# A change to a kernel

A Trainium2 kernel in raw Bass. Each change is traced through the code before it is run; then its result is given, and at the end why.

## The inputs

The reference program's inputs, by name, type and shape:

~~~text
x: float32 [1250, 1024]
src: int32 [20000]
dst: int32 [20000]
L0_gnn_rms_w: float32 [1024]
L0_gnn_W_down: float32 [1024, 256]
L0_gnn_Wl: float32 [256, 256]
L0_gnn_Wr: float32 [256, 256]
L0_gnn_att: float32 [4, 64]
L0_gnn_W_up: float32 [256, 1024]
L0_ffn_w_gate: float32 [352, 1024]
L0_ffn_w_up: float32 [352, 1024]
L0_ffn_w_down: float32 [1024, 352]
~~~

## The kernel

This version passes the check below. Parts that the changes do not touch are left out, as marked.

~~~python
from contextlib import ExitStack
import concourse.bass as bass
from concourse import mybir
N, IN, HID, H, D = 1250, 1024, 256, 4, 64
E, INTER, FP4 = 20000, 352, 16
P = 128
NB = 10
BN = N // NB
TILES = -(-E // P)
STEPS = TILES + NB - 1
PAIRS = STEPS // 2
PADDED = STEPS + 4
FOURS = -(-STEPS // 4)
KC = IN // P
CH = 2 * BN
# ... lines 16 to 21 stand in the diff
EXT = 2 * H + 1
BIG = 1e30
FAR = 5000.0
RING = 4
UP_BANKS = ((3, 4), (1, 2))
DOWN_BANKS = (0, 3)
SPLIT = 112
QCOLS = (P, P, INTER - 2 * P)
MAGIC = 1.5 * 2.0 ** 22
class Chain:
    def __init__(self, engine, semaphore):
        self.engine, self.semaphore, self.base, self.k = engine, semaphore, 0, 0
    def link(self, instruction):
        instruction.then_inc(self.semaphore, 1)
        self.k += 1
        self.engine.wait_ge(self.semaphore, self.base + self.k)
    def enter(self, index, each):
        self.before, self.each = self.base + self.k, each
        self.base, self.k = self.before + index * each, 0
# ... lines 41 to 43 left out
def gnn_ffn(nc, x, xT, src, dst, rms, w_down, w_lr, att, w_up, f_gu, f_down, out, xl_table, gu_table, dn_table):
    fp32, bf16, i32 = mybir.dt.float32, mybir.dt.bfloat16, mybir.dt.int32
    ALU, ACT, AX = mybir.AluOpType, mybir.ActivationFunctionType, mybir.AxisListType
    ctx = ExitStack()
    with ctx:
        def sb(name, shape, dt=fp32):
# ... lines 50 to 57 stand in the diff
            def take(self, *shape, parts=P):
                size = 1
                for n in shape:
# ... lines 61 to 67 stand in the diff
                return view.rearrange(f"p ({' '.join(names)}) -> p {' '.join(names)}",
                                      **{c: n for c, n in zip(names[1:], shape[1:])})
        c0 = Cursor()
        xT_sb = c0.take(KC, N)
        x_rows = c0.take(NB, IN, parts=BN)
        wd_sb = c0.take(KC, HID)
        wlr_sb = c0.take(2, W2)
# ... lines 75 to 98 stand in the diff
        f_y = c1.take(IN, parts=BN)
        f_v = c1.take(IN, parts=BN)
# ... lines 101 to 112 left out
        xr_all = sb("xr_all", [P, NB * PARTS * HID // 2])
        xr_parts = xr_all[0:BN, :].bitcast(bf16).rearrange("p (b a f) -> p b a f", b=NB, a=PARTS)
# ... lines 115 to 127 stand in the diff
        att_row = sb("att_row", [P, HID])
        rms_sb = sb("rms_sb", [P, KC])
        idx = sb("idx", [P, STEPS], i32)
        rel = sb("rel", [P, PADDED])
# ... lines 132 to 138 stand in the diff
        act_msg = sb("act_msg", [P, 2, W2])
        q_max = sb("q_max", [P, NQ])
# ... lines 141 to 146 left out
        r_y = sb("r_y", [BN, NB])
        r_t = sb("r_t", [BN, NB])
        r_half = sb("r_half", [BN, NB])
        neg_mean = sb("neg_mean", [BN, NB])
        shift = neg_mean
        extras = xr_all[:, 0:STEPS * EXT].rearrange("p (s e) -> p s e", e=EXT)
        seg_last = sb("seg_last", [PAIRS, 256])
        node_ext = sb("node_ext", [BN, NB, EXT])
# ... lines 155 to 160 stand in the diff
        thresholds = ty[:, 0:16]
        below = ty[:, 16:32]
        last_block = ty[:, 32:34]
        tile_end = ty[:, 34:36]
# ... lines 165 to 178 stand in the diff
        m_bwd = xp[:, 1024:2048].rearrange("p (h e) -> p h e", h=H)
        m_e = xp[:, 2048:3072].rearrange("p (h e) -> p h e", h=H)
# ... lines 181 to 189 left out
        edges_in, params_in, xT_in, x_in, lr_in, att_in = (
            sem(n) for n in ("edges_in", "params_in", "xT_in", "x_in", "lr_in", "att_in"))
        edges_blank, iotas_done, ones_done, idents_done = (
            sem(n) for n in ("edges_blank", "iotas_done", "ones_done", "idents_done"))
        dve_own = sem("dve_own")
        passed_ready, tile_no_ready, chosen_ready, step_edges_ready, tables_ready = (
# ... lines 196 to 213 stand in the diff
        shifted, exp_in, exp_done, weighted_ready, step_summed = (
            sem(n) for n in ("shifted", "exp_in", "exp_done", "weighted_ready", "step_summed"))
        zeros_done = sem("zeros_done")
        wu_in, weights_back, x_back = sem("wu_in"), sem("weights_back"), sem("x_back")
# ... lines 218 to 222 left out
        gu_ready, gate_read, gu_used, h_rounding_in, h_exact, hq_ready, hq_turned, hq_copied = (
            sem(n) for n in ("gu_ready", "gate_read", "gu_used", "h_rounding_in", "h_exact", "hq_ready", "hq_turned",
                             "hq_copied"))
        down_ready, out_ready, out_stored = sem("down_ready"), sem("out_ready"), sem("out_stored")
# ... lines 227 to 235 stand in the diff
                n = gu_rows(t)
                sp.dma_start(gu_t[:, :, t * P:t * P + n], q_turned[:, :, 0:n]).then_inc(wq_stored, 16)
            else:
                at = (t - FP4_TILES) * 2 * P
                sp.dma_start(dn_table[0:2 * P, at:at + 2 * P].rearrange("(c p) n -> p c n", p=P),
                             q_turned[:, 0:4, :].rearrange("p (c j) n -> p c (j n)", c=2)).then_inc(wq_stored, 16)
                sp.dma_start(dn_table[2 * P:INTER, at:at + 2 * P],
                             q_turned[0:QCOLS[2], 4:6, :].rearrange("p j n -> p (j n)")).then_inc(wq_stored, 16)
        @block.sync
        def _(sp):
            sp.wait_ge(edges_blank, 1)
            for t, edges in enumerate((src, dst)):
                full = E // P - P
                sp.dma_start(edge_i[:, t, 0, :], edges[0:P * P].rearrange("(p e) -> p e", p=P)).then_inc(edges_in, 16)
                sp.dma_start(edge_i[0:full, t, 1, :],
                             edges[P * P:(P + full) * P].rearrange("(p e) -> p e", p=full)).then_inc(edges_in, 16)
                sp.dma_start(edge_i[full:full + 1, t, 1, 0:E % P],
# ... lines 253 to 283 stand in the diff
            sp.dma_start(x1[SPLIT:BN], xv[SPLIT:BN]).then_inc(x_back, 16)
            sp.dma_start(wu_sb, w_up.rearrange("(c p) f -> p c f", p=P)).then_inc(wu_in, 16)
            sp.wait_ge(wq_stored, 16 * WQ_STORES)
            sp.dma_start(gu_sb, gu_table.rearrange("(c p) n -> p c n", p=P)).then_inc(weights_back, 16)
            sp.dma_start(dn_sb[:, 0:2, :], dn_table[0:2 * P].rearrange("(c p) n -> p c n", p=P)).then_inc(weights_back, 16)
# ... lines 289 to 296 left out
        def _(pool):
            nc.gpsimd.iota(count_i[:, :], pattern=[[1, STEPS]], base=0, channel_multiplier=0).then_inc(iotas_done, 1)
            nc.gpsimd.iota(part_i[:, :], pattern=[[P, 2]], base=0, channel_multiplier=1).then_inc(iotas_done, 1)
            nc.gpsimd.iota(slide_i[:, :], pattern=[[1, P + 3]], base=-1, channel_multiplier=-1).then_inc(iotas_done, 1)
            pool.wait_ge(var_ready, 2)
# ... lines 302 to 310 stand in the diff
                    out=gathered[:, s, :], out_offset=None, in_=xl_table[:, :],
                    in_offset=bass.IndirectOffsetOnAxis(ap=idx[:, s:s + 1], axis=0),
# ... lines 313 to 316 left out
        def _(act):
            def exact_below(v, w, t):
                act.wait_ge(q_exact_in, t)
                nc.scalar.activation(w, v, ACT.Copy, scale=1.0 - 2.0 ** -24).then_inc(q_exact, 1)
            def turned_out(t):
                for half in range(2):
                    act.wait_ge(wq_turned, 2 * t + half + 1)
                    if t and half == 0:
                        act.wait_ge(wq_stored, 16 * (t if t <= FP4_TILES else FP4_TILES + 2 * (t - FP4_TILES)))
                    if t < FP4_TILES:
                        n = gu_rows(t)
                        nc.scalar.activation(
                            q_turned[:, 4 * half:4 * half + 4, 0:n],
                            bank[6 + half][:, :].rearrange("p (c n) -> p c n", c=4)[:, :, 0:n], ACT.Copy).then_inc(wq_copied, 1)
                    elif half == 0:
                        nc.scalar.activation(q_turned[:, 0:4, :], bank[6][:, :].rearrange("p (c n) -> p c n", c=4),
                                             ACT.Copy).then_inc(wq_copied, 1)
                    else:
                        nc.scalar.activation(q_turned[0:QCOLS[2], 4:6, :],
                                             bank[7][0:QCOLS[2], 0:2 * P].rearrange("p (c n) -> p c n", c=2),
                                             ACT.Copy).then_inc(wq_copied, 1)
            act.wait_ge(c_ready, 1)
# ... lines 339 to 361 stand in the diff
                                     ACT.Copy).then_inc(onehotT_copied, 1)
            def leaky(g, slot):
                act.wait_ge(msg_added, g + 1)
                nc.scalar.activation(act_msg[:, slot, :], msg[:, slot, :], ACT.Relu, scale=0.8).then_inc(act_ready, 1)
# ... lines 366 to 384 left out
            for n in range(3):
                act.wait_ge(pairs_ready, n + 1)
                if n < 2:
                    nc.scalar.activation(m_e[:, 2 * n:2 * n + 2, :], bank[n][0:PAIRS, :].rearrange("p (h e) -> p h e", h=2),
                                         ACT.Copy).then_inc(pairs_copied, 1)
                else:
# ... lines 391 to 397 stand in the diff
                    act.wait_ge(up_ready, 2 * b - 2)
                nc.scalar.activation(attendedT[:, slot, :, :],
                                     bank[(0, 7)[slot]][:, 0:2 * BN].rearrange("p (c n) -> p c n", c=2),
                                     ACT.Copy).then_inc(attended_copied, 1)
# ... lines 402 to 460 left out
        def _(dve):
# ... lines 462 to 514 left out
            def quantise(y, v, w, m, q, n, width, rounding, exact, count):
                blocks = width // FP4
                def b3(a):
                    return a.rearrange("p (g e) -> p g e", e=FP4)
                def per_block(a):
                    return a[0:n, 0:blocks].unsqueeze(2).broadcast_to([n, blocks, FP4])
                link(nc.vector.tensor_reduce(q_max[0:n, 0:blocks], b3(y), AX.X, ALU.max, apply_absolute_value=True))
                link(nc.vector.tensor_scalar(q_scale[0:n, 0:blocks], q_max[0:n, 0:blocks], 1.0 / 6.0, 1e-12, ALU.mult, ALU.max))
                link(nc.vector.reciprocal(q_max[0:n, 0:blocks], q_scale[0:n, 0:blocks]))
                nc.vector.tensor_tensor(b3(v), b3(y), per_block(q_max), ALU.mult).then_inc(rounding, 1)
                dve.wait_ge(rounding, count)
                link(nc.vector.tensor_scalar(m.bitcast(i32), v.bitcast(i32), 0x7F800000, None, ALU.bitwise_and))
                link(nc.vector.tensor_scalar(m, m, 1.0, MAGIC, ALU.max, ALU.mult))
                dve.wait_ge(exact, count)
                link(nc.vector.tensor_scalar(w.bitcast(i32), w.bitcast(i32), 1, None, ALU.bitwise_or))
                link(nc.vector.tensor_tensor(w, w, m, ALU.add))
# ... lines 531 to 544 stand in the diff
                    link(nc.vector.bn_stats(stats[:, half, :], x_rows[:, b, half * 512:half * 512 + 512]))
                link(nc.vector.bn_aggr(mean_var[:, b, :], stats[:, :, :].rearrange("p a b -> p (a b)")))
            nc.vector.tensor_scalar(r_a[:, :], mean_var[:, :, 1], 1.0 + 1e-6, 1e-11, ALU.mult, ALU.add).then_inc(var_ready, 1)
            nc.vector.tensor_scalar(neg_mean[:, :], mean_var[:, :, 0], -1.0, None, ALU.mult).then_inc(var_ready, 1)
# ... lines 549 to 551 left out
            link(nc.vector.tensor_scalar(r_t[:, :], r_t[:, :], -0.5, 1.5, ALU.mult, ALU.add))
            link(nc.vector.tensor_tensor(r_y[:, :], r_y[:, :], r_t[:, :], ALU.mult))
# ... lines 554 to 583 stand in the diff
                                                   rel[:, bass.ds(2 * g + u, 1)], None, ALU.is_equal)
                done.then_inc(onehot_ready, 1)
            def add_source(g, slot, turn):
# ... lines 587 to 604 stand in the diff
                dve.wait_ge(dve_weighed, g + 1)
                nc.vector.tensor_reduce(score[:, bass.ds(2 * g, 2), :],
                                        act_msg[:, slot, :].rearrange("p (u h d) -> p u h d", u=2, h=H),
                                        AX.X, ALU.add).then_inc(att_done, 1)
# ... lines 609 to 625 left out
            dve.wait_ge(act_ready, PAIRS - 2)
            add_source(PAIRS - 1, 0, 16 * ((PAIRS + 1) // 2))
# ... lines 628 to 635 stand in the diff
            nc.vector.tensor_copy(carry[:, 1:2], seg_pair[:, 255:256]).then_inc(ends_ready, 1)
# ... lines 637 to 679 left out
            dve.wait_ge(max_turned, 1)
# ... lines 681 to 691 stand in the diff
            def weigh_source(g, slot):
# ... lines 693 to 713 stand in the diff
            link(nc.vector.tensor_copy(node_ext[:, :, :], sums))
            own_p = self_rest
            link(nc.vector.tensor_tensor(own_p[:, :, :], node_ext[:, :, H:2 * H],
                                         node_ext[:, :, 2 * H:EXT].broadcast_to([BN, NB, H]), ALU.subtract))
            link(nc.vector.tensor_scalar(own_p[:, :, :], own_p[:, :, :], 1.0, None, ALU.add))
# ... lines 719 to 727 stand in the diff
                                               bank[n][0:BN, :].rearrange("p (b f) -> p b f", b=2), ALU.add)
# ... lines 729 to 804 left out
        def _(pe):
# ... lines 806 to 812 left out
            for t in range(2):
                at = bank[7][:, (t + 1) * STEPS:(t + 2) * STEPS]
                mm(at, edge_f[:, t, 0, :], chosen[:, 0, :], start=True, stop=False)
                last = mm(at, edge_f[0:TILES - P, t, 1, :], chosen[0:TILES - P, 1, :], start=False, stop=True)
            last.then_inc(step_edges_ready, 1)
            pe.wait_ge(wd_ready, 1)
            for half in range(2):
                for k in range(KC):
                    last = mm(bank[4][:, half:half + 1], wd_sb[:, k, half * P:half * P + P], ones[:, 0:1],
                              start=(k == 0), stop=(k == KC - 1))
            last.then_inc(c_ready, 1)
            pe.wait_ge(c_copied, 1)
            pe.wait_ge(lr_in, 16)
# ... lines 826 to 851 stand in the diff
                    for k in range(KC):
                        last = mm(bank[half][:, 0:CH], wd_sb[:, k, half * P:half * P + P],
                                  xT_sb[:, k, bass.ds(c * CH, CH)], start=(k == 0), stop=(k == KC - 1))
# ... lines 855 to 865 stand in the diff
                    last = nc.tensor.transpose(bank[slot][0:BN, u * P // 2:(u + 1) * P // 2].bitcast(bf16),
                                               onehot[:, slot, u, :], ident_bf[:, :])
                last.then_inc(onehotT_ready, 1)
            def target_rows(g, slot, blocks):
                pe.wait_ge(onehotT_copied, g + 1)
                for u in range(2):
                    for a in range(PARTS):
# ... lines 873 to 881 stand in the diff
                return [nc.s_assert_within((word >> (4 * j)) & 15, min_val=0, max_val=NB - 1,
                                           skip_runtime_bounds_check_because="a digit is the number of a block")
                        for j in range(digits_read)]
# ... lines 885 to 887 left out
            blocks = blocks_of(0)
# ... lines 889 to 892 left out
            with pe.Fori(0, (PAIRS - 3) // 2) as i:
                blocks = blocks_of(i + 1)
                for u in range(2):
                    g, slot = 2 * i + 2 + u, u
# ... lines 897 to 908 stand in the diff
                    for u in range(2):
                        last = nc.tensor.transpose(bank[n][0:PAIRS, h * 256 + u * P:h * 256 + u * P + P],
                                                   pairs[:, u, 2 * n + h, :], ident)
                last.then_inc(pairs_ready, 1)
            for u in range(2):
                last = nc.tensor.transpose(bank[2][0:PAIRS, u * P:u * P + P],
# ... lines 915 to 934 left out
            for u in range(2):
                last = nc.tensor.transpose(bank[2][:, u * PAIRS:(u + 1) * PAIRS], seg_last[:, u * P:(u + 1) * P], small)
            last.then_inc(max_turned, 1)
            pe.wait_ge(zeros_done, 1)
            for n in range(6):
                mm(bank[n][:, :], zeros[0:1, 0:P], zeros[0:1, :], start=True, stop=True)
            def sum_step(g, slot, blocks):
# ... lines 942 to 957 stand in the diff
                    last = nc.tensor.transpose(bank[(0, 7)[slot]][:, c * BN:(c + 1) * BN],
                                               attended[:, slot, c * P:(c + 1) * P],
                                               ident[0:BN, 0:BN])
                last.then_inc(attended_turned, 1)
            def project_up(b, slot):
# ... lines 963 to 965 left out
                for half in range(2):
                    for c in range(2):
                        last = mm(bank[UP_BANKS[slot][half]][0:BN, :], attendedT[:, slot, c, :],
# ... lines 969 to 1034 left out
def kernel(x, src, dst, L0_gnn_rms_w, L0_gnn_W_down, L0_gnn_Wl, L0_gnn_Wr, L0_gnn_att, L0_gnn_W_up,
# ... lines 1036 to 1054 left out
    nc = bacc.Bacc("TRN2", target_bir_lowering=False, num_devices=1)
    args = [nc.dram_tensor(name, a.shape, mybir.dt.from_np(a.dtype), kind="ExternalInput").ap()
# ... lines 1057 to 1063 stand in the diff
    result = run_bass_kernel_spmd(nc, [arrays], core_ids=[0])
    return result.results[0]["out"]
~~~

## The check

Each version is built for the chip and then run in the instruction-level simulator with its race detector on. The run must end, and the outputs must be finite and agree with the reference within bounds. A version can fail by a data race, a semaphore race, a deadlock, NaN or inf, wrong values, a read of memory that it has not written, or a refusal by the build. The simulator fills memory that was never written with NaN and refuses most reads of bytes that still belong to an earlier tile.

## Change 1, to the kernel above

~~~diff
--- before.py
+++ after.py
@@ -16,6 +16,7 @@
 CHUNKS = N // CH
 PARTS = 3
 W2 = 2 * HID
+ROW = HID + H
 GU = 2 * INTER
 NQ = IN // FP4
 NQH = INTER // FP4
@@ -50,8 +51,8 @@
             return ctx.enter_context(nc.sbuf_tensor(name, shape, dt))
         def sem(name):
             return ctx.enter_context(nc.semaphore(name))
-        arena = sb("arena", [P, STEPS * HID])
-        gathered = arena[:, :].rearrange("p (s f) -> p s f", f=HID)
+        arena = sb("arena", [P, STEPS * ROW])
+        gathered = arena[:, :].rearrange("p (s f) -> p s f", f=ROW)
         class Cursor:
             def __init__(self, at=0):
                 self.at = at
@@ -61,7 +62,7 @@
                     size *= n
                 view = arena[0:parts, self.at:self.at + size]
                 self.at += size
-                assert self.at <= STEPS * HID
+                assert self.at <= STEPS * ROW
                 if len(shape) == 1:
                     return view
                 names = "abcd"[:len(shape)]
@@ -75,24 +76,30 @@
         hT = c0.take(2, CH)
         cT = c0.take(2, BN)
         cW = c0.take(W2, parts=BN)
-        centred = c0.take(2, W2, parts=BN)
+        centred = c0.take(W2, parts=BN)
         xr_sb = c0.take(NB, HID, parts=BN)
         rest = c0.take(2, HID, parts=BN)
         self_sum = c0.take(2, HID, parts=BN)
-        xl_sb = c0.take(NB, HID, parts=BN)
-        q_in = c0.take(IN)
+        weighed_l = c0.take(2, HID, parts=BN)
+        xl_sb = c0.take(NB, ROW, parts=BN)
+        count_i = c0.take(STEPS).bitcast(i32)
+        slide_i = c0.take(P + 3).bitcast(i32)
+        QUANTISER_AT = STEPS * ROW - 6 * IN - KC * P
+        assert c0.at <= QUANTISER_AT
+        c0 = Cursor(QUANTISER_AT)
+        q_in = c0.take(2, IN)
         q_v = c0.take(IN)
         q_w = c0.take(IN)
         q_m = c0.take(IN)
         q_out = c0.take(IN)
         q_turned = c0.take(KC, P)
         c1 = Cursor()
-        xl_back = c1.take(NB, HID, parts=BN)
+        xl_back = c1.take(NB, ROW, parts=BN)
         gu_sb = c1.take(KC, GU)
         dn_sb = c1.take(3, IN)
         wu_sb = c1.take(2, IN)
         x1 = c1.take(NB, IN, parts=BN)
-        BACK_STEPS = -(-c1.at // HID)
+        BACK_STEPS = -(-c1.at // ROW)
         merged = c1.take(NB, HID, parts=BN)
         attended = c1.take(2, HID, parts=BN)
         attendedT = c1.take(2, 2, BN)
@@ -115,13 +122,11 @@
         self_parts = sb("self_parts", [BN, NB, PARTS, H], bf16)
         self_score = sb("self_score", [BN, NB, H])
         self_rest = sb("self_rest", [BN, NB, H])
-        count_i = c0.take(STEPS).bitcast(i32)
         count_row = sb("count_row", [P, STEPS])
         count_bf = sb("count_bf", [P, P], bf16)
         part_i = sb("part_i", [P, 2], i32)
         part_no = sb("part_no", [P, 2])
         ones = sb("ones", [P, P])
-        slide_i = c0.take(P + 3).bitcast(i32)
         slide = sb("slide", [P, P + 3])
         ident = slide[:, 1:P + 1]
         ident_bf = sb("ident_bf", [P, P], bf16)
@@ -132,7 +137,6 @@
         four_blocks = sb("four_blocks", [1, FOURS], i32)
         seg = sb("seg", [P, STEPS])
         score = sb("score", [P, STEPS, H])
-        dst_self = sb("dst_self", [P, STEPS, H])
         onehot = sb("onehot", [P, 2, 2, BN], bf16)
         onehotT = sb("onehotT", [BN, 2, 2, P], bf16)
         msg = sb("msg", [P, 2, W2])
@@ -155,6 +159,7 @@
         psum = ctx.enter_context(nc.psum_tensor("psum", [P, 8, 512], fp32))
         bank = [psum[:, n, :] for n in range(8)]
         sum_at = psum[:, 0:5, :].rearrange("p a b -> p (a b)")
+        self_at = psum[:, 4:6, :].rearrange("p a b -> p (a b)")
         edge_i = msg[:, 0, :].bitcast(i32).rearrange("p (t g e) -> p t g e", t=2, g=2)
         edge_f = msg[:, 1, :].rearrange("p (t g e) -> p t g e", t=2, g=2)
         ty = act_msg[:, :, :].rearrange("p a b -> p (a b)")
@@ -165,14 +170,13 @@
         passed = ty[:, 40:40 + 2 * STEPS].rearrange("p (g s) -> p g s", g=2)
         tile_no = ty[:, 400:400 + STEPS]
         chosen = ty[:, 600:600 + 2 * STEPS].rearrange("p (g s) -> p g s", g=2)
-        weighted = msg
-        wide_onehot = ty[:, 0:4 * BN].rearrange("p (s u n) -> p s u n", s=2, u=2)
-        zeros = ty[:, 500:1012]
+        wide_onehot = ty[:, 0:8 * BN].rearrange("p (s u n) -> p s u n", s=4, u=2)
+        zeros = msg[:, 0, :]
         digits = ty[0:1, 600:600 + 4 * FOURS]
         digit = digits.rearrange("p (n j) -> p j n", j=4)
         four = ty[0:1, 800:800 + FOURS]
-        inside = dst_self[:, :, 0]
-        inside2 = dst_self[:, :, 1]
+        inside = ty[:, 40:40 + STEPS]
+        inside2 = ty[:, 40 + STEPS:40 + 2 * STEPS]
         xp = xr_all[0:PAIRS, :]
         assert NB * PARTS * HID // 2 >= 3 * H * 256
         m_fwd = xp[:, 0:1024].rearrange("p (h e) -> p h e", h=H)
@@ -196,18 +200,19 @@
             sem(n) for n in ("passed_ready", "tile_no_ready", "chosen_ready", "step_edges_ready", "tables_ready"))
         wd_ready, c_ready, c_copied, cw_ready, cw_copied = (
             sem(n) for n in ("wd_ready", "c_ready", "c_copied", "cw_ready", "cw_copied"))
-        var_ready, power_ready, h_ready, h_copied, lr_ready, centred_ready, lr_scaled, split_done = (
+        var_ready, power_ready, h_ready, h_copied, lr_ready, centred_ready, split_done = (
             sem(n) for n in ("var_ready", "power_ready", "h_ready", "h_copied", "lr_ready", "centred_ready",
-                             "lr_scaled", "split_done"))
+                             "split_done"))
         xl_stored, xl_in = sem("xl_stored"), sem("xl_in")
-        wq_in, wq_ready, wq_turned, wq_copied, wq_stored = (
-            sem(n) for n in ("wq_in", "wq_ready", "wq_turned", "wq_copied", "wq_stored"))
+        wq_in = [sem(f"wq_in{r}") for r in range(2)]
+        wq_ready, wq_turned, wq_copied, wq_stored = (
+            sem(n) for n in ("wq_ready", "wq_turned", "wq_copied", "wq_stored"))
         q_exact_in, q_exact = sem("q_exact_in"), sem("q_exact")
         gathered_in = [sem(f"gathered_in{r}") for r in range(RING)]
-        dve_weighed, leaked = sem("dve_weighed"), sem("leaked")
-        onehot_ready, onehotT_ready, onehotT_copied, xr_ready, msg_added, selfs_read, act_ready, att_done = (
+        dve_weighed = sem("dve_weighed")
+        onehot_ready, onehotT_ready, onehotT_copied, xr_ready, msg_added, act_ready, att_done = (
             sem(n) for n in ("onehot_ready", "onehotT_ready", "onehotT_copied", "xr_ready", "msg_added",
-                             "selfs_read", "act_ready", "att_done"))
+                             "act_ready", "att_done"))
         scores_ready, pairs_ready, pairs_copied, ends_ready, ends_turned, runs_ready, runs_turned, max_ready, max_turned = (
             sem(n) for n in ("scores_ready", "pairs_ready", "pairs_copied", "ends_ready", "ends_turned",
                              "runs_ready", "runs_turned", "max_ready", "max_turned"))
@@ -227,9 +232,17 @@
         block = ctx.enter_context(nc.Block())
         FP4_TILES = 6
         DN_TILES = 4
+        EARLY_TILES = 3
         def gu_rows(t):
             return P if t < 5 else GU - 5 * P
         WQ_STORES = FP4_TILES + 2 * DN_TILES
+        def load_weights(sp, t):
+            if t < FP4_TILES:
+                n = gu_rows(t)
+                sp.dma_start(q_in[0:n, t % 2, :], f_gu[t * P:t * P + n, :]).then_inc(wq_in[t % 2], 16)
+            else:
+                sp.dma_start(q_in[:, t % 2, 0:2 * INTER].rearrange("p (j i) -> p j i", j=2),
+                             f_down.rearrange("(t j p) i -> t p j i", j=2, p=P)[t - FP4_TILES]).then_inc(wq_in[t % 2], 16)
         def store_quantised(sp, t, gu_t):
             sp.wait_ge(wq_copied, 2 * (t + 1))
             if t < FP4_TILES:
@@ -253,31 +266,27 @@
                              edges[(P + full) * P:E].rearrange("(p e) -> p e", p=1)).then_inc(edges_in, 16)
             sp.dma_start(wd_sb, w_down.rearrange("(c p) f -> p c f", p=P)).then_inc(params_in, 16)
             sp.dma_start(rms_sb[:, :], rms).then_inc(params_in, 16)
+            for t in range(2):
+                load_weights(sp, t)
             sp.dma_start(xT_sb, xT.rearrange("(c p) n -> p c n", p=P)).then_inc(xT_in, 16)
             sp.dma_start(wlr_sb, w_lr.rearrange("(c p) f -> p c f", p=P)).then_inc(lr_in, 16)
             xv = x.rearrange("(b p) f -> p b f", p=BN)
             sp.dma_start(x_rows[0:SPLIT], xv[0:SPLIT]).then_inc(x_in, 16)
             sp.dma_start(x_rows[SPLIT:BN], xv[SPLIT:BN]).then_inc(x_in, 16)
             sp.dma_start(att_row[:, :], att.partition_broadcast(P)).then_inc(att_in, 16)
-            dn_v = f_down.rearrange("(t j p) i -> t p j i", j=2, p=P)
-            gu_t = gu_table.rearrange("(c p) n -> p c n", p=P)
-            for t in range(FP4_TILES + DN_TILES):
-                if t:
-                    sp.wait_ge(q_exact_in, t)
-                if t < FP4_TILES:
-                    n = gu_rows(t)
-                    sp.dma_start(q_in[0:n], f_gu[t * P:t * P + n, :]).then_inc(wq_in, 16)
-                else:
-                    sp.dma_start(q_in[:, 0:2 * INTER].rearrange("p (j i) -> p j i", j=2),
-                                 dn_v[t - FP4_TILES]).then_inc(wq_in, 16)
-                if t:
-                    store_quantised(sp, t - 1, gu_t)
-            store_quantised(sp, FP4_TILES + DN_TILES - 1, gu_t)
-            sp.wait_ge(lr_scaled, 2 * NB)
+            def quantise_tiles(tiles):
+                for t in tiles:
+                    store_quantised(sp, t, gu_table.rearrange("(c p) n -> p c n", p=P))
+                    if t + 2 < FP4_TILES + DN_TILES:
+                        sp.wait_ge(q_exact_in, t + 1)
+                        load_weights(sp, t + 2)
+            quantise_tiles(range(EARLY_TILES))
+            sp.wait_ge(split_done, CHUNKS)
             tv = xl_table.rearrange("(b p) f -> p b f", p=BN)
             sp.dma_start(tv[0:SPLIT], xl_sb[0:SPLIT, :, :]).then_inc(xl_stored, 16)
             sp.dma_start(tv[SPLIT:BN], xl_sb[SPLIT:BN, :, :]).then_inc(xl_stored, 16)
-            sp.wait_ge(weighted_ready, BACK_STEPS // 2)
+            quantise_tiles(range(EARLY_TILES, FP4_TILES + DN_TILES))
+            sp.wait_ge(step_summed, -(-BACK_STEPS // 2))
             sp.dma_start(xl_back[0:SPLIT], tv[0:SPLIT]).then_inc(xl_in, 16)
             sp.dma_start(xl_back[SPLIT:BN], tv[SPLIT:BN]).then_inc(xl_in, 16)
             sp.dma_start(x1[0:SPLIT], xv[0:SPLIT]).then_inc(x_back, 16)
@@ -302,9 +311,10 @@
             nc.gpsimd.tensor_tensor(r_y[:, :], r_a[:, :], r_half[:, :], ALU.pow).then_inc(power_ready, 1)
             pool.wait_ge(xl_stored, 32)
             pool.wait_ge(tables_ready, 1)
-            pool.wait_ge(split_done, CHUNKS)
-            pool.wait_ge(wq_stored, 16 * WQ_STORES)
+            pool.wait_ge(split_done, CHUNKS + 1)
             for s in range(STEPS):
+                if s == QUANTISER_AT // ROW:
+                    pool.wait_ge(wq_stored, 16 * WQ_STORES)
                 if s >= RING:
                     pool.wait_ge(gathered_in[s % RING], 16 * (s // RING))
                 nc.gpsimd.indirect_dma_start(
@@ -339,23 +349,18 @@
             nc.scalar.activation(cT, bank[4][:, 0:2].unsqueeze(2).broadcast_to([P, 2, BN]), ACT.Copy).then_inc(c_copied, 1)
             act.wait_ge(cw_ready, 1)
             nc.scalar.activation(cW, bank[5][0:BN, :], ACT.Copy).then_inc(cw_copied, 1)
-            for t in range(FP4_TILES + DN_TILES):
-                n = gu_rows(t) if t < FP4_TILES else P
-                w = IN if t < FP4_TILES else 2 * INTER
-                exact_below(q_v[0:n, 0:w], q_w[0:n, 0:w], t + 1)
-                turned_out(t)
+            def quantise_tiles(tiles):
+                for t in tiles:
+                    n = gu_rows(t) if t < FP4_TILES else P
+                    w = IN if t < FP4_TILES else 2 * INTER
+                    exact_below(q_v[0:n, 0:w], q_w[0:n, 0:w], t + 1)
+                    turned_out(t)
+            quantise_tiles(range(EARLY_TILES))
             with act.Fori(0, CHUNKS) as c:
                 for half in range(2):
                     act.wait_ge(h_ready, 2 * c + half + 1)
                     nc.scalar.activation(hT[:, half, :], bank[half][:, 0:CH], ACT.Copy).then_inc(h_copied, 1)
-                for u in range(2):
-                    act.wait_ge(centred_ready, 2 * c + u + 3)
-                    nc.scalar.activation(xl_sb[:, bass.ds(2 * c + u, 1), :].rearrange("p a f -> p (a f)"),
-                                         centred[:, u, 0:HID], ACT.Copy,
-                                         scale=r_y[:, bass.ds(2 * c + u, 1)]).then_inc(lr_scaled, 1)
-                    nc.scalar.activation(xr_sb[:, bass.ds(2 * c + u, 1), :].rearrange("p a f -> p (a f)"),
-                                         centred[:, u, HID:W2], ACT.Copy,
-                                         scale=r_y[:, bass.ds(2 * c + u, 1)]).then_inc(lr_scaled, 1)
+            quantise_tiles(range(EARLY_TILES, FP4_TILES + DN_TILES))
             def onehots_out(g, slot):
                 nc.scalar.activation(onehotT[:, slot, :, :],
                                      bank[slot][0:BN, 0:P].bitcast(bf16).rearrange("p (u e) -> p u e", u=2),
@@ -391,7 +396,7 @@
                     nc.scalar.activation(seg_pair, bank[2][0:PAIRS, 0:2 * P], ACT.Copy).then_inc(pairs_copied, 1)
             act.wait_ge(exp_in, 1)
             nc.scalar.activation(extras[:, :, 0:H], score[:, :, :], ACT.Exp).then_inc(exp_done, 1)
-            nc.scalar.activation(extras[:, :, H:2 * H], dst_self[:, :, :], ACT.Exp, scale=-1.0).then_inc(exp_done, 1)
+            nc.scalar.activation(extras[:, :, H:2 * H], extras[:, :, H:2 * H], ACT.Exp, scale=-1.0).then_inc(exp_done, 1)
             def attended_out(b, slot):
                 act.wait_ge(attended_turned, b + 1)
                 if not isinstance(b, int):
@@ -531,14 +536,16 @@
                 link(nc.vector.tensor_tensor(w, w, m, ALU.subtract))
                 return nc.vector.tensor_tensor(b3(q), b3(w), per_block(q_scale), ALU.mult)
             Q_LINKS = 8
-            for t in range(FP4_TILES + DN_TILES):
-                n = gu_rows(t) if t < FP4_TILES else P
-                w = IN if t < FP4_TILES else 2 * INTER
-                dve.wait_ge(wq_in, 16 * (t + 1))
-                if t:
-                    dve.wait_ge(wq_turned, 2 * t)
-                quantise(q_in[0:n, 0:w], q_v[0:n, 0:w], q_w[0:n, 0:w], q_m[0:n, 0:w], q_out[0:n, 0:w],
-                         n, w, q_exact_in, q_exact, t + 1).then_inc(wq_ready, 1)
+            def quantise_tiles(tiles):
+                for t in tiles:
+                    n = gu_rows(t) if t < FP4_TILES else P
+                    w = IN if t < FP4_TILES else 2 * INTER
+                    dve.wait_ge(wq_in[t % 2], 16 * (t // 2 + 1))
+                    if t:
+                        dve.wait_ge(wq_turned, 2 * t)
+                    quantise(q_in[0:n, t % 2, 0:w], q_v[0:n, 0:w], q_w[0:n, 0:w], q_m[0:n, 0:w], q_out[0:n, 0:w],
+                             n, w, q_exact_in, q_exact, t + 1).then_inc(wq_ready, 1)
+            quantise_tiles(range(EARLY_TILES))
             dve.wait_ge(x_in, 32)
             for b in range(NB):
                 for half in range(2):
@@ -554,30 +561,42 @@
             dve.wait_ge(cw_copied, 1)
             dve.wait_ge(att_in, 16)
             with dve.Fori(0, CHUNKS) as c:
-                own.enter(c, 8)
-                for u in range(2):
+                own.enter(c, 14)
+                for u in range(2):
+                    block_u = bass.ds(2 * c + u, 1)
                     dve.wait_ge(lr_ready, 2 * c + u + 1)
-                    nc.vector.scalar_tensor_tensor(centred[:, u, :], cW, neg_mean[:, bass.ds(2 * c + u, 1)],
-                                                   bank[2 + u][0:BN, :], ALU.mult, ALU.add).then_inc(centred_ready, 1)
-                dve.wait_ge(lr_scaled, 4 * c + 4)
+                    nc.vector.scalar_tensor_tensor(centred, cW, neg_mean[:, block_u], bank[2 + u][0:BN, :], ALU.mult,
+                                                   ALU.add).then_inc(centred_ready, 1)
+                    dve.wait_ge(centred_ready, 2 * c + u + 3)
+                    link(nc.vector.tensor_scalar(xl_sb[:, block_u, 0:HID].rearrange("p a f -> p (a f)"), centred[:, 0:HID],
+                                                 r_y[:, block_u], None, ALU.mult))
+                    link(nc.vector.tensor_scalar(xr_sb[:, block_u, :].rearrange("p a f -> p (a f)"), centred[:, HID:W2],
+                                                 r_y[:, block_u], None, ALU.mult))
                 two = bass.ds(2 * c, 2)
+                xl_two = xl_sb[:, two, 0:HID]
+                att_two = att_row[0:BN, :].unsqueeze(1).broadcast_to([BN, 2, HID])
+                link(nc.vector.scalar_tensor_tensor(weighed_l, xl_two, 0.2, att_two, ALU.mult, ALU.mult))
+                link(nc.vector.tensor_reduce(xl_sb[:, two, HID:ROW], weighed_l.rearrange("p u (h d) -> p u h d", h=H),
+                                             AX.X, ALU.add))
+                link(nc.vector.tensor_tensor(self_sum, xl_two, xr_sb[:, two, :], ALU.add))
+                link(nc.vector.tensor_scalar(self_sum, self_sum, 0.8, 0.0, ALU.mult, ALU.max))
+                link(nc.vector.tensor_tensor(self_sum, self_sum, att_two, ALU.mult))
+                link(nc.vector.tensor_reduce(self_score[:, two, :], self_sum.rearrange("p u (h d) -> p u h d", h=H), AX.X,
+                                             ALU.add))
                 link(nc.vector.tensor_copy(xr_parts[:, two, 0, :], xr_sb[:, two, :]))
                 link(nc.vector.tensor_tensor(rest, xr_sb[:, two, :], xr_parts[:, two, 0, :], ALU.subtract))
                 link(nc.vector.tensor_copy(xr_parts[:, two, 1, :], rest))
                 link(nc.vector.tensor_tensor(rest, rest, xr_parts[:, two, 1, :], ALU.subtract))
-                link(nc.vector.tensor_copy(xr_parts[:, two, 2, :], rest))
-                link(nc.vector.tensor_tensor(self_sum, xl_sb[:, two, :], xr_sb[:, two, :], ALU.add))
-                link(nc.vector.scalar_tensor_tensor(self_sum, self_sum, 0.2, self_sum, ALU.mult, ALU.max))
-                link(nc.vector.tensor_tensor(self_sum, self_sum, att_row[0:BN, :].unsqueeze(1).broadcast_to([BN, 2, HID]), ALU.mult))
-                nc.vector.tensor_reduce(self_score[:, two, :], self_sum.rearrange("p u (h d) -> p u h d", h=H), AX.X,
-                                        ALU.add).then_inc(split_done, 1)
+                nc.vector.tensor_copy(xr_parts[:, two, 2, :], rest).then_inc(split_done, 1)
                 dve.wait_ge(split_done, c + 1)
             own.leave(CHUNKS)
+            link(nc.vector.tensor_tensor(self_score[:, :, :], self_score[:, :, :], xl_sb[:, :, HID:ROW], ALU.add))
             link(nc.vector.tensor_copy(self_parts[:, :, 0, :], self_score[:, :, :]))
             link(nc.vector.tensor_tensor(self_rest[:, :, :], self_score[:, :, :], self_parts[:, :, 0, :], ALU.subtract))
             link(nc.vector.tensor_copy(self_parts[:, :, 1, :], self_rest[:, :, :]))
             link(nc.vector.tensor_tensor(self_rest[:, :, :], self_rest[:, :, :], self_parts[:, :, 1, :], ALU.subtract))
             nc.vector.tensor_copy(self_parts[:, :, 2, :], self_rest[:, :, :]).then_inc(split_done, 1)
+            quantise_tiles(range(EARLY_TILES, FP4_TILES + DN_TILES))
             def onehots(g, slot):
                 for u in range(2):
                     done = nc.vector.tensor_scalar(onehot[:, slot, u, :], count_bf[:, 0:BN],
@@ -587,18 +606,11 @@
                 dve.wait_ge(xr_ready, g + 1)
                 for u in range(2):
                     dve.wait_ge(gathered_in[(2 * slot + u) % RING], turn)
-                nc.vector.tensor_tensor(msg[:, slot, :], bank[2 + slot][:, :],
-                                        gathered[:, bass.ds(2 * g, 2), :].rearrange("p u f -> p (u f)"),
-                                        ALU.add).then_inc(msg_added, 1)
-                nc.vector.tensor_reduce(
-                    dst_self[:, bass.ds(2 * g, 2), :],
-                    bank[4 + slot][:, 0:2 * PARTS * H].rearrange("p (u a h) -> p u h a", u=2, a=PARTS),
-                    AX.X, ALU.add).then_inc(selfs_read, 1)
+                nc.vector.tensor_tensor(msg[:, slot, :].rearrange("p (u f) -> p u f", u=2),
+                                        bank[2 + slot][:, :].rearrange("p (u f) -> p u f", u=2),
+                                        gathered[:, bass.ds(2 * g, 2), 0:HID], ALU.add).then_inc(msg_added, 1)
             def weigh(g, slot):
                 dve.wait_ge(act_ready, g + 1)
-                nc.vector.scalar_tensor_tensor(act_msg[:, slot, :], msg[:, slot, :], 0.2, act_msg[:, slot, :], ALU.mult,
-                                               ALU.add).then_inc(leaked, 1)
-                dve.wait_ge(leaked, g + 1)
                 nc.vector.tensor_tensor(act_msg[:, slot, :].rearrange("p (u f) -> p u f", u=2),
                                         act_msg[:, slot, :].rearrange("p (u f) -> p u f", u=2),
                                         att_row[:, :].unsqueeze(1).broadcast_to([P, 2, HID]), ALU.mult).then_inc(dve_weighed, 1)
@@ -628,8 +640,13 @@
             weigh(PAIRS - 2, 1)
             weigh(PAIRS - 1, 0)
             dve.wait_ge(att_done, PAIRS)
-            dve.wait_ge(selfs_read, PAIRS)
-            nc.vector.tensor_tensor(score[:, :, :], score[:, :, :], dst_self[:, :, :], ALU.subtract).then_inc(scores_ready, 1)
+            link(nc.vector.tensor_tensor(score[:, :, :], score[:, :, :], gathered[:, :, HID:ROW], ALU.add))
+            dve.wait_ge(xr_ready, PAIRS)
+            in_bank = bank[4].shape[-1] // H
+            for n, (first, last) in enumerate(((0, in_bank), (in_bank, STEPS))):
+                nc.vector.tensor_tensor(score[:, first:last, :], score[:, first:last, :],
+                                        bank[4 + n][:, 0:(last - first) * H].rearrange("p (s h) -> p s h", h=H),
+                                        ALU.subtract).then_inc(scores_ready, 1)
             dve.wait_ge(pairs_copied, 3)
             link(nc.vector.tensor_tensor(same_l[:, 1:], seg_pair[:, 1:], seg_pair[:, 0:255], ALU.is_equal))
             nc.vector.tensor_copy(carry[:, 0:1], seg_pair[:, 0:1])
@@ -681,11 +698,11 @@
             for n in range(2):
                 for h in range(2):
                     link(nc.vector.tensor_copy(
-                        dst_self[:, :, 2 * n + h].rearrange("p (q u) -> p u q", u=2),
+                        extras[:, :, H + 2 * n + h].rearrange("p (q u) -> p u q", u=2),
                         bank[n][:, h * STEPS:(h + 1) * STEPS].rearrange("p (u q) -> p u q", u=2)))
             link(nc.vector.tensor_copy(extras[:, :, 2 * H].rearrange("p (q u) -> p u q", u=2),
                                        bank[2][:, 0:STEPS].rearrange("p (u q) -> p u q", u=2)))
-            nc.vector.tensor_tensor(score[:, :, :], score[:, :, :], dst_self[:, :, :], ALU.subtract).then_inc(exp_in, 1)
+            nc.vector.tensor_tensor(score[:, :, :], score[:, :, :], extras[:, :, H:2 * H], ALU.subtract).then_inc(exp_in, 1)
             dve.wait_ge(exp_done, 2)
             nc.vector.tensor_tensor(extras[:, :, H:2 * H], extras[:, :, H:2 * H],
                                     extras[:, :, 2 * H:EXT].broadcast_to([P, STEPS, H]), ALU.mult).then_inc(shifted, 1)
@@ -693,21 +710,21 @@
                 for u in range(2):
                     nc.vector.tensor_scalar(wide_onehot[:, slot, u, :], count_row[:, 0:BN],
                                             rel[:, bass.ds(2 * g + u, 1)], None, ALU.is_equal)
+                rows = gathered[:, bass.ds(2 * g, 2), 0:HID].rearrange("p u (h d) -> p u h d", h=H)
                 nc.vector.tensor_tensor(
-                    weighted[:, slot, :].rearrange("p (u h d) -> p u h d", u=2, h=H),
-                    gathered[:, bass.ds(2 * g, 2), :].rearrange("p u (h d) -> p u h d", h=H),
-                    extras[:, bass.ds(2 * g, 2), 0:H].unsqueeze(3).broadcast_to([P, 2, H, D]),
+                    rows, rows, extras[:, bass.ds(2 * g, 2), 0:H].unsqueeze(3).broadcast_to([P, 2, H, D]),
                     ALU.mult).then_inc(weighted_ready, 1)
             dve.wait_ge(shifted, 1)
             nc.vector.memset(zeros[0:1, :], 0.0).then_inc(zeros_done, 1)
-            weigh_source(0, 0)
-            weigh_source(1, 1)
-            with dve.Fori(0, (PAIRS - 3) // 2) as i:
-                for u in range(2):
-                    dve.wait_ge(step_summed, 2 * i + u + 1)
-                    weigh_source(2 * i + 2 + u, u)
-            dve.wait_ge(step_summed, PAIRS - 2)
-            weigh_source(PAIRS - 1, 0)
+            for g in range(4):
+                weigh_source(g, g)
+            with dve.Fori(0, PAIRS // 4 - 1) as i:
+                for u in range(4):
+                    dve.wait_ge(step_summed, 4 * i + u + 1)
+                    weigh_source(4 * i + 4 + u, u)
+            for g in range(PAIRS - PAIRS % 4, PAIRS):
+                dve.wait_ge(step_summed, g - 3)
+                weigh_source(g, g % 4)
             dve.wait_ge(step_summed, PAIRS)
             dve.wait_ge(xl_in, 32)
             sums = bank[5][0:BN, 0:NB * EXT].rearrange("p (b e) -> p b e", e=EXT)
@@ -719,9 +736,9 @@
             link(nc.vector.tensor_tensor(self_score[:, :, :], node_ext[:, :, 0:H], own_p[:, :, :], ALU.add))
             link(nc.vector.tensor_scalar(self_score[:, :, :], self_score[:, :, :], 1e-16, None, ALU.add))
             link(nc.vector.reciprocal(self_score[:, :, :], self_score[:, :, :]))
-            link(nc.vector.tensor_tensor(merged.rearrange("p b (h d) -> p (b h) d", h=H),
-                                         xl_back.rearrange("p b (h d) -> p (b h) d", h=H),
-                                         own_p[:, :, :].rearrange("p b h -> p (b h)").unsqueeze(2).broadcast_to([BN, NB * H, D]),
+            link(nc.vector.tensor_tensor(merged.rearrange("p b (h d) -> p b h d", h=H),
+                                         xl_back[:, :, 0:HID].rearrange("p b (h d) -> p b h d", h=H),
+                                         own_p[:, :, :].unsqueeze(3).broadcast_to([BN, NB, H, D]),
                                          ALU.mult))
             for n in range(NB // 2):
                 done = nc.vector.tensor_tensor(merged[:, 2 * n:2 * n + 2, :], merged[:, 2 * n:2 * n + 2, :],
@@ -826,26 +843,28 @@
             for half in range(2):
                 last = mm(bank[5][0:BN, :], cT[:, half, :], wlr_sb[:, half, :], start=(half == 0), stop=(half == 1))
             last.then_inc(cw_ready, 1)
+            def turn_weights(tiles):
+                for t in tiles:
+                    pe.wait_ge(wq_ready, t + 1)
+                    for half in range(2):
+                        if t:
+                            pe.wait_ge(wq_copied, 2 * (t - 1) + half + 1)
+                        if t < FP4_TILES:
+                            n = gu_rows(t)
+                            for c in range(4):
+                                k = 4 * half + c
+                                last = nc.tensor.transpose(bank[6 + half][:, c * P:c * P + n], q_out[0:n, k * P:k * P + P],
+                                                           ident[0:n, 0:n])
+                        else:
+                            for k in range(2) if half == 0 else (2,):
+                                for j in range(2):
+                                    c = 2 * k + j if half == 0 else j
+                                    last = nc.tensor.transpose(
+                                        bank[6 + half][0:QCOLS[k], c * P:c * P + P],
+                                        q_out[:, j * INTER + k * P:j * INTER + k * P + QCOLS[k]], ident)
+                        last.then_inc(wq_turned, 1)
             pe.wait_ge(tables_ready, 1)
-            for t in range(FP4_TILES + DN_TILES):
-                pe.wait_ge(wq_ready, t + 1)
-                for half in range(2):
-                    if t:
-                        pe.wait_ge(wq_copied, 2 * (t - 1) + half + 1)
-                    if t < FP4_TILES:
-                        n = gu_rows(t)
-                        for c in range(4):
-                            k = 4 * half + c
-                            last = nc.tensor.transpose(bank[6 + half][:, c * P:c * P + n], q_out[0:n, k * P:k * P + P],
-                                                       ident[0:n, 0:n])
-                    else:
-                        for k in range(2) if half == 0 else (2,):
-                            for j in range(2):
-                                c = 2 * k + j if half == 0 else j
-                                last = nc.tensor.transpose(
-                                    bank[6 + half][0:QCOLS[k], c * P:c * P + P],
-                                    q_out[:, j * INTER + k * P:j * INTER + k * P + QCOLS[k]], ident)
-                    last.then_inc(wq_turned, 1)
+            turn_weights(range(EARLY_TILES))
             pe.wait_ge(xT_in, 16)
             with pe.Fori(0, CHUNKS) as c:
                 for half in range(2):
@@ -855,11 +874,12 @@
                     last.then_inc(h_ready, 1)
                 pe.wait_ge(h_copied, 2 * c + 2)
                 for u in range(2):
-                    pe.wait_ge(centred_ready, 2 * c + 2)
+                    pe.wait_ge(centred_ready, 2 * c + u + 1)
                     for half in range(2):
                         last = mm(bank[2 + u][0:BN, :], hT[:, half, u * BN:u * BN + BN], wlr_sb[:, half, :],
                                   start=(half == 0), stop=(half == 1))
                     last.then_inc(lr_ready, 1)
+            turn_weights(range(EARLY_TILES, FP4_TILES + DN_TILES))
             def turn_onehots(g, slot):
                 pe.wait_ge(onehot_ready, g + 1)
                 for u in range(2):
@@ -873,9 +893,10 @@
                         mm(bank[2 + slot][:, u * HID:(u + 1) * HID], onehotT[:, slot, u, :],
                            xr_parts[:, bass.ds(blocks[u], 1), a, :].rearrange("p a f -> p (a f)"),
                            start=(a == 0), stop=(a == PARTS - 1))
-                    last = mm(bank[4 + slot][:, u * PARTS * H:(u + 1) * PARTS * H], onehotT[:, slot, u, :],
-                              self_parts[:, bass.ds(blocks[u], 1), :, :].rearrange("p a b h -> p (a b h)"),
-                              start=True, stop=True)
+                    for a in range(PARTS):
+                        last = mm(self_at[:, bass.ds((2 * g + u) * H, H)], onehotT[:, slot, u, :],
+                                  self_parts[:, bass.ds(blocks[u], 1), a, :].rearrange("p a h -> p (a h)"),
+                                  start=(a == 0), stop=(a == PARTS - 1))
                 last.then_inc(xr_ready, 1)
             def blocks_of(n, digits_read=4):
                 word = pe.value_load(four_blocks[0:1, bass.ds(n, 1)], min_val=0, max_val=0x9999)
@@ -897,12 +918,10 @@
                     pe.wait_ge(onehotT_copied, g)
                     turn_onehots(g + 1, 1 - slot)
                     pe.wait_ge(msg_added, g - 1)
-                    pe.wait_ge(selfs_read, g - 1)
                     target_rows(g, slot, blocks[2 * u:2 * u + 2])
             pe.wait_ge(msg_added, PAIRS - 2)
-            pe.wait_ge(selfs_read, PAIRS - 2)
             target_rows(PAIRS - 1, 0, blocks_of(FOURS - 1, 2))
-            pe.wait_ge(scores_ready, 1)
+            pe.wait_ge(scores_ready, 2)
             pairs = score[:, :, :].rearrange("p (q u) h -> p u h q", u=2)
             for n in range(2):
                 for h in range(2):
@@ -942,16 +961,19 @@
                 pe.wait_ge(weighted_ready, g + 1)
                 for u in range(2):
                     mm(sum_at[0:BN, bass.ds(blocks[u] * HID, HID)], wide_onehot[:, slot, u, :],
-                              weighted[:, slot, u * HID:(u + 1) * HID], start=False, stop=True, skip_group_check=True)
+                       gathered[:, bass.ds(2 * g + u, 1), 0:HID].rearrange("p a f -> p (a f)"),
+                       start=False, stop=True, skip_group_check=True)
                     last = mm(bank[5][0:BN, bass.ds(blocks[u] * EXT, EXT)], wide_onehot[:, slot, u, :],
                               extras[:, bass.ds(2 * g + u, 1), :].rearrange("p a e -> p (a e)"),
                               start=False, stop=True, skip_group_check=True)
                 last.then_inc(step_summed, 1)
-            with pe.Fori(0, (PAIRS - 1) // 2) as i:
-                blocks = blocks_of(i)
-                for u in range(2):
-                    sum_step(2 * i + u, u, blocks[2 * u:2 * u + 2])
-            sum_step(PAIRS - 1, 0, blocks_of(FOURS - 1, 2))
+            with pe.Fori(0, PAIRS // 4) as i:
+                blocks = blocks_of(2 * i) + blocks_of(2 * i + 1)
+                for u in range(4):
+                    sum_step(4 * i + u, u, blocks[2 * u:2 * u + 2])
+            blocks = blocks_of(FOURS - 2) + blocks_of(FOURS - 1, 2)
+            for g in range(PAIRS - PAIRS % 4, PAIRS):
+                sum_step(g, g % 4, blocks[2 * (g % 4):2 * (g % 4) + 2])
             def turn_attended(b, slot):
                 pe.wait_ge(attended_ready, b + 1)
                 for c in range(2):
@@ -1057,7 +1079,7 @@
             for name, a in arrays.items()]
     fp32 = mybir.dt.float32
     out = nc.dram_tensor("out", (N, IN), fp32, kind="ExternalOutput").ap()
-    xl_table = nc.dram_tensor("xl_table", (N, HID), fp32, kind="Internal").ap()
+    xl_table = nc.dram_tensor("xl_table", (N, ROW), fp32, kind="Internal").ap()
     gu_table = nc.dram_tensor("gu_table", (IN, GU), fp32, kind="Internal").ap()
     dn_table = nc.dram_tensor("dn_table", (INTER, IN), fp32, kind="Internal").ap()
     gnn_ffn(nc, *args, out, xl_table, gu_table, dn_table)
~~~

### Trace

1. Hunks in the diff's order.
- `ROW = HID + H` = 260. The arena is `STEPS * ROW`, and `gathered` rows have 260 columns.
- c0 is laid out again: `centred` single, `weighed_l` new, `xl_sb` of ROW, `count_i`/`slide_i` moved, `q_in` doubled, quantiser at `QUANTISER_AT`. c1 has `xl_back` of ROW and a new BACK_STEPS.
- `dst_self` goes. `self_at` covers banks 4-5, `wide_onehot` has four slots, `zeros` moves into msg, and `inside`/`inside2` into `ty`.
- Semaphores `lr_scaled`, `leaked`, `selfs_read` go; `wq_in` becomes two.
- SP: prefetch `load_weights`, quantiser split 3 + 7, xl store between them, `step_summed` before the reload.
- Pool: `split_done` 6, and a gate at step `QUANTISER_AT // ROW`.
- ACT: no lr scaling; exp in place on extras.
- DVE: split quantiser, 14-link chunk loop, three-dimensional message add, no leaky step, new score sums, maxima in extras, in-place weighing over four slots.
- PE: split turning, `2 * c + u + 1`, three self matmuls, `scores_ready` 2, sums over four slots.
- `xl_table` is (N, ROW).

2. Constants: TILES 157, STEPS 166, PAIRS 83, FOURS 42, CHUNKS 5. The arena grows by 166*4*4 = 2656 bytes per partition, and the removed `dst_self` was [P, 166, 4] fp32 = 2656 bytes. Space is unchanged.

3. Does the c0 layout overlap? xT 10000, x_rows 20240, wd 22288, wlr 23312, hT 23812, cT 24062, cW 24574, centred 25086, xr 27646, rest 28158, self_sum 28670, weighed_l 29182, xl 31782, count_i 31948, slide_i 32079. QUANTISER_AT = 43160 - 6144 - 1024 = 35992, so the assert holds. The quantiser takes 2048 + 4096 + 1024 = 7168 and ends at 43160 exactly. Step 137 ends at 35880; step 138 reaches 36140 and is the first overlap. 35992 // 260 = 138, so `pool.wait_ge(wq_stored, 16 * WQ_STORES)` stands at the right step.

4. May the gathers overwrite the lower arena earlier? They wait for `xl_stored` 32, `tables_ready` and `split_done` 6. The sixth increment follows the linked `self_score + xl_sb[:, :, HID:ROW]`, the last read of xl_sb by DVE. DVE has by then waited on every `lr_ready`, which covers the PE reads of xT, hT and wlr. Closed.

5. Quantiser pipeline. Tiles 0 and 1 are loaded at once, and tile t+2 after `q_exact_in` t+1. That increment sits on `v = y * ...`, the last read of `y`. DVE waits `wq_in[t % 2]` at `16 * (t // 2 + 1)`: 16, 16, 32, ... 80 for t = 9. Only one load per semaphore is in flight. Can the split deadlock? SP stores 0-2 and loads 2-4, then waits `split_done` 5; DVE needs early tiles 0-2, then chunks. ACT and PE have the same order: three tiles, chunks, seven tiles. ACT at t = 3 needs `wq_stored` 48, from stores 0-2 before the SP's pause. No cycle.

6. Chunk loop. Links per trip: 2 per u = 4, then weighed, reduce, add, scale, mult, reduce = 10, then four copies/subtractions = 14, matching `own.enter(c, 14)`. The fifteenth instruction carries `split_done`, which is waited on.

7. `centred_ready`: the passing PE wait of 2 at c = 0 and ACT wait of `2 * c + u + 3` imply two increments before the loop, on lines left out. With them, the value after the write (c, u) is 2c+u+3, as DVE now waits. PE overwrites bank 2+u after (c-1, u), which is 2c+u+1. At c = 0 does the weaker wait of 1 matter? Those two increments are not printed; in any case the PE has by then waited on `wq_ready` 3. Nothing printed makes it a fault.

8. ACT no longer waits on `centred_ready`, so is hT rewritten too soon? Copy c+1 waits `h_ready` 2c+3, carried by a matmul issued after chunk c's lr matmuls. The Trainium skill's TensorE page says matmuls start and complete in program order, so those lr reads are over. Banks 0 and 1 are held by `h_copied`. Closed.

9. View legality: `xl_sb[:, block_u, 0:HID].rearrange("p a f -> p (a f)")` merges a dim of size 1 whose stride differs from 256. `xr_parts[:, ds, a, :].rearrange("p a f -> p (a f)")` in the passing kernel has the same form, stride 768 against 256.

10. Values. leaky(m) = 0.2m + relu(0.8m). The score becomes att·relu(0.8m) + 0.2 att·xl, without 0.2 att·xr. The self score lacks the same term for the same target, and only their difference is used. The extra columns are written by `tensor_reduce(xl_sb[:, two, HID:ROW])` before the store and are gathered with the row. Correct.

11. `self_at`: column `(2 * g + u) * H` reaches 664 at most of 1024; multiples of 4 never cross column 512. Does `start=True` on each group hurt earlier columns? The Trainium skill's PSUM page says that flag clears bits, not data, over the bank; each group of three finishes before the next opens, and bank 2+slot is another bank. Earlier sums survive. DVE reads banks 4 and 5 after `xr_ready` PAIRS, 512 and 152 columns, one PSUM input each. PE then waits `scores_ready` 2. Other uses of those banks are before the edges or after `scores_ready` 2.

12. Removed `selfs_read` waits on PE protected bank 4+slot reuse, which no longer occurs. Removed `leaked` guarded a write that is gone; `act_ready` now orders the multiply directly.

13. `extras` shares `xr_all` with the segment buffers `xp`. The new writes follow `dve.wait_ge(max_turned, 1)`, as the write to `extras[:, :, 2 * H]` does, and are linked. ACT's in-place exp waits `exp_in`, and DVE waits `exp_done` 2. Closed.

14. `inside` at ty 40..205 and `inside2` at 206..371 cover `passed` 40..371 but stop short of tile_no at 400. Their users are left out; nothing printed reads `passed` after the step edges. `zeros` in msg slot 0: ACT's last read is covered by `weigh(PAIRS - 1, 0)` waiting `act_ready` 83.

15. Weighing: g = 0..3 first, the loop of 19 trips covers 4..79, the tail 80..82 on slots 0..2. Slot reuse needs `step_summed` g-3: the loop gives 4i+u+1 for g = 4i+4+u, and the tail gives 77..79. `wide_onehot` takes 1000 of 1024 columns.

16. PE sums: 20 trips read words 2i and 2i+1, eight digits for four pairs; i = 19 reads words 38, 39. The tail reads 40 and two digits of 41, giving pairs 80, 81, 82. Eight digit values live at once raise register use; no limit is printed. The matmul reads the in-place rows after `weighted_ready`.

17. Reload: c1 through x1 is 2600 + 5632 + 3072 + 2048 + 10240 = 23592, so BACK_STEPS = 91 and the wait is 46. Pairs 0..45 cover 92*260 = 23920 columns, and PE reads `0:HID` of each row. Waiting on `step_summed` rather than `weighted_ready` fits, because PE now reads the rows themselves. `merged` starts past that point and is written after `step_summed` 83.

18. No fault is found in the printed lines. The riskiest new access is the gather over the live quantiser, closed by the gate at s = 138; next are the in-place rows, closed by `step_summed` 46. What remains is unseen: the users of `inside` and the register count on PE. The forecast is a pass.

Verdict before the run: it passes the check (chance of passing: 84 in 100).

### Result

The version passed the check.

## Why change 1 passed

A near version failed with a semaphore race:

~~~text
SemaphoreRace: DVE (I-1179) waits for semaphore $130 wq_in >= 16, which can be met by SP (I-61) (incremented it to 16) and also by SP (I-62) (incremented it to 32): on hardware the wait may pass after either.
~~~

From that version to this one:

~~~diff
--- before.py
+++ after.py
@@ -205,6 +205,7 @@
                              "split_done"))
         xl_stored, xl_in = sem("xl_stored"), sem("xl_in")
-        wq_in, wq_ready, wq_turned, wq_copied, wq_stored = (
-            sem(n) for n in ("wq_in", "wq_ready", "wq_turned", "wq_copied", "wq_stored"))
+        wq_in = [sem(f"wq_in{r}") for r in range(2)]
+        wq_ready, wq_turned, wq_copied, wq_stored = (
+            sem(n) for n in ("wq_ready", "wq_turned", "wq_copied", "wq_stored"))
         q_exact_in, q_exact = sem("q_exact_in"), sem("q_exact")
         gathered_in = [sem(f"gathered_in{r}") for r in range(RING)]
@@ -239,8 +240,8 @@
             if t < FP4_TILES:
                 n = gu_rows(t)
-                sp.dma_start(q_in[0:n, t % 2, :], f_gu[t * P:t * P + n, :]).then_inc(wq_in, 16)
+                sp.dma_start(q_in[0:n, t % 2, :], f_gu[t * P:t * P + n, :]).then_inc(wq_in[t % 2], 16)
             else:
                 sp.dma_start(q_in[:, t % 2, 0:2 * INTER].rearrange("p (j i) -> p j i", j=2),
-                             f_down.rearrange("(t j p) i -> t p j i", j=2, p=P)[t - FP4_TILES]).then_inc(wq_in, 16)
+                             f_down.rearrange("(t j p) i -> t p j i", j=2, p=P)[t - FP4_TILES]).then_inc(wq_in[t % 2], 16)
         def store_quantised(sp, t, gu_t):
             sp.wait_ge(wq_copied, 2 * (t + 1))
@@ -311,5 +312,5 @@
             pool.wait_ge(xl_stored, 32)
             pool.wait_ge(tables_ready, 1)
-            pool.wait_ge(split_done, CHUNKS)
+            pool.wait_ge(split_done, CHUNKS + 1)
             for s in range(STEPS):
                 if s == QUANTISER_AT // ROW:
@@ -540,5 +541,5 @@
                     n = gu_rows(t) if t < FP4_TILES else P
                     w = IN if t < FP4_TILES else 2 * INTER
-                    dve.wait_ge(wq_in, 16 * (t + 1))
+                    dve.wait_ge(wq_in[t % 2], 16 * (t // 2 + 1))
                     if t:
                         dve.wait_ge(wq_turned, 2 * t)
~~~

The change issues two weight loads back to back, `for t in range(2): load_weights(sp, t)`, with no wait between them. In the near version both incremented one `wq_in`, and DVE waited `dve.wait_ge(wq_in, 16 * (t + 1))`. The message says the wait for 16 can be met by SP I-61 and also by SP I-62; they raise `wq_in` to 16 and to 32, so they are its first two increments, the loads of tiles 0 and 1.

The deciding rule is in the message and in the Trainium skill's DMA page: a DMA's 16 comes from engines that finish independently, so two DMAs in flight on one semaphore can reach 16 before the first has landed. It asks for one semaphore per in-flight slot.

This version has `wq_in[t % 2]`, matching the two `q_in` slots, and waits `16 * (t // 2 + 1)`. Tile t+2 reuses a semaphore only after `sp.wait_ge(q_exact_in, t + 1)`. That increment sits on the multiply that last reads `q_in` for tile t, and DVE reached it after the full count for that load. So each semaphore has one load in flight, and its last waits are for 80, at tiles 8 and 9.

The kernel before the change could share one semaphore because SP waited `q_exact_in` t before loading tile t. On a chip the near version could quantise partly stale weights (not run).

The trace in hindsight. The forecast was right. Step 5 decided it: "Only one load per semaphore is in flight", with waits rising 16, 16, 32 up to 80; the near version's message shows what that prevents. Step 18 nevertheless ranked the gather over the quantiser as riskiest.

Step 17 is false in "`merged` starts past that point", after 23920 columns: `merged` starts at 23592, inside the rows of pairs 0..45. The same step's closing wait, `step_summed` 83, still protects it. Step 6's "fifteenth instruction" leaves out the two that write `centred`: the one with `split_done` is the seventeenth of the trip, and the 14 links are right.

Steps 7 and 14 rested on left-out lines: the two earlier `centred_ready` increments and the users of `inside`. The pass settles both for the simulator, and the PE register doubt of step 16 for the build.

To carry over. When a change prefetches DMA loads into two slots with no wait between them, and each load is waited for on its own, check that each slot has its own semaphore, and that a slot's next load is issued only after a wait which implies that its previous load was fully counted.
